# A change to a kernel

A Trainium2 kernel in Tile for eight cores. Each change is traced through the code before it is run; then its result is given, and at the end why.

## The inputs

From the reference program:

~~~python
kernel_name = 'mk_conv_attn_hybrid_d2_conv_nchw256_7828d5'
~~~

The reference program's inputs, by name, type and shape, before any split over the cores:

~~~text
x: bfloat16 [8, 256, 32, 32]
L0_conv_w_qkv: bfloat16 [256, 1536]
L0_conv_b_qkv: bfloat16 [1536]
L0_conv_w_out: bfloat16 [512, 256]
L0_conv_b_out: bfloat16 [256]
L1_attn_W: bfloat16 [256, 256]
L1_ffn_router_w: bfloat16 [8, 256]
L1_ffn_w1: bfloat16 [8, 256, 256]
L1_ffn_b1: bfloat16 [8, 256]
L1_ffn_w2: bfloat16 [8, 256, 256]
L1_ffn_b2: bfloat16 [8, 256]
~~~

## The kernel

This version passes the check below. Parts that the changes do not touch are left out, as marked.

~~~python
import concourse.bass as bass
import concourse.tile as tile
from concourse import mybir
from concourse.libnrt import PhysicalAddress, get_dma_mask_from_physical, logical_to_physical_core_id
F32 = mybir.dt.float32
BF16 = mybir.dt.bfloat16
ACTF = mybir.ActivationFunctionType
ALU = mybir.AluOpType
AX = mybir.AxisListType
GROUPS = [list(range(8))]
def input_shard_spec():
    return {"x": (("core_a", "core_b", "hbm"), None, None, None)}
def make_ident(nc, t):
    nc.gpsimd.memset(t, 0.0)
    nc.gpsimd.affine_select(
        out=t, in_=t, compare_op=ALU.not_equal, fill=1.0, base=0,
        pattern=[[-1, 128]], channel_multiplier=1,
    )
def kernel(tc, ins, outs):
# ... lines 20 to 28 left out
    with tc.tile_pool(name="const", bufs=1) as cp, \
         tc.tile_pool(name="ps", bufs=1, space=bass.MemoryType.PSUM) as pp:
        def big(n, dt=F32):
            return pp.tile([128, 4096 // (4 if dt == F32 else 2)], dt, name=n, tag="big", bufs=3)
        def mm(n, dt=F32):
            return pp.tile([128, 2048 // (4 if dt == F32 else 2)], dt, name=n, tag="mm", bufs=2)
        xT = cp.tile([128, 2, 1024], BF16, name="xT")
        wq = cp.tile([128, 2, 1536], BF16, name="wq")
        bq_st = cp.tile([128, 2, 64], BF16, name="bq_st")
        wz = cp.tile([128, 512], BF16, name="wz")
# ... lines 39 to 50 left out
        ident = cp.tile([128, 128], BF16, name="ident")
        make_ident(nc, ident[:])
        bv = cp.tile([128, 8, 64], BF16, name="bv")
        nc.gpsimd.dma_start(out=bv[:], in_=b_qkv.rearrange("(h t d) -> h t d", h=8, t=3)[:, 2, :].partition_broadcast(128))
        bo = cp.tile([128, 256], BF16, name="bo")
        nc.gpsimd.dma_start(out=bo[:], in_=b_out[:].partition_broadcast(128))
        wo = cp.tile([128, 8, 256], BF16, name="wo")
# ... lines 58 to 60 left out
        Wt = cp.tile([128, 2, 256], BF16, name="Wt")
        nc.sync.dma_start(out=Wt[:], in_=W.rearrange("(k p) d -> p k d", p=128))
        rb_st = cp.tile([128, 2, 256], BF16, name="rb_st")
# ... lines 64 to 66 left out
        b2t = cp.tile([128, 256], BF16, name="b2t")
        nc.gpsimd.memset(b2t[:], 0.0)
        nc.sync.dma_start(out=b2t[0:8, :], in_=b2[:])
        w1t = cp.tile([128, 8, 2, 256], BF16, name="w1t")
        w2t = cp.tile([128, 8, 2, 256], BF16, name="w2t")
        for e0 in range(0, 8, 2):
            nc.sync.dma_start(out=w1t[:, e0:e0 + 2], in_=w1[e0:e0 + 2].rearrange("e (k p) f -> p e k f", p=128))
            nc.sync.dma_start(out=w2t[:, e0:e0 + 2], in_=w2[e0:e0 + 2].rearrange("e (k p) f -> p e k f", p=128))
        neghalf = cp.tile([128, 8], F32, name="neghalf")
        nc.gpsimd.memset(neghalf[:], -0.5)
        rev = cp.tile([128, 4, 8], F32, name="rev")
        for e in range(8):
            nc.gpsimd.memset(rev[:, :, e:e + 1], float(8 - e))
        bqT = cp.tile([128, 24], F32, name="bqT")
        bq8 = cp.tile([128, 1], F32, name="bq8")
        rbT = cp.tile([128, 2, 2, 8], BF16, name="rbT")
        b1T = cp.tile([128, 2, 8], F32, name="b1T")
        ones = cp.tile([128, 128], F32, name="ones")
        nc.gpsimd.memset(ones[:], 1.0)
        half = cp.tile([128, 1], F32, name="half")
        nc.gpsimd.memset(half[:], 0.5)
        ibo = cp.tile([128, 128], BF16, name="ibo")
        nc.gpsimd.memset(ibo[:], 1.0 / 128)
# ... lines 90 to 100 stand in the diff
        k_sb = cp.tile([128, 8, 1024], BF16, name="k_sb")
        v_sb = cp.tile([128, 8, 512], BF16, name="v_sb")
        resT = cp.tile([128, 8, 512], BF16, name="resT")
        Z = cp.tile([128, 9, 8], F32, name="Z")
        shift = cp.tile([128, 1], F32, name="shift")
        sched = tc.manual_schedule(engines={PE, ACT, DVE, POOL})
        sched.__enter__()
        def proj_q(h, on_act=False):
            ps = mm("psq")
            for kc in range(2):
                for hf in range(2):
                    nc.tensor.matmul(ps[hf * 64:hf * 64 + 64, :], lhsT=wq5[:, kc, h, 0, :],
                                     rhs=xT[:, kc, hf * 512:hf * 512 + 512], start=kc == 0, stop=kc == 1)
            if on_act:
                nc.scalar.activation(out=q_sb[:, h, :], in_=ps[:], func=ACTF.Identity, bias=bq8[:], scale=0.125)
            else:
                nc.vector.tensor_scalar(out=q_sb[:, h, :], in0=ps[:], scalar1=bqT[:, 3 * h:3 * h + 1], scalar2=0.125, op0=ALU.add, op1=ALU.mult)
        def proj_k(h, hf):
            ps = mm("psk")
            for kc in range(2):
                for dup in range(2):
                    nc.tensor.matmul(ps[dup * 64:dup * 64 + 64, :], lhsT=wq5[:, kc, h, 1, :],
                                     rhs=xT[:, kc, hf * 512:hf * 512 + 512], start=kc == 0, stop=kc == 1)
            nc.vector.tensor_scalar(out=k_sb[:, h, hf * 512:hf * 512 + 512], in0=ps[:], scalar1=bqT[:, 3 * h + 1:3 * h + 2], scalar2=None, op0=ALU.add)
        def proj_v(jt):
            ps = mm("psv")
            for kc in range(2):
                nc.tensor.matmul(ps[:], lhsT=xT[:, kc, jt * 128:jt * 128 + 128], rhs=wq5[:, kc, :, 2, :], start=kc == 0, stop=kc == 1)
            nc.vector.tensor_tensor(out=v_sb[:, jt, :], in0=ps[:], in1=bv[:].rearrange("p h d -> p (h d)"), op=ALU.add)
        osum = {}
        def obank(c):
            t = osum[c // 2]
            o = (c % 2) * 256
            return (t[:, o:o + 256], t[:, 512 + o:512 + o + 256])
        def opre_a(p):
            t = osum[p] = big("osum")
            for hf in range(2):
                nc.tensor.matmul(t[:, hf * 512:hf * 512 + 512], lhsT=ibo[:], rhs=bo[:].unsqueeze(1).to_broadcast([128, 2, 256]), start=True, stop=False, skip_group_check=True)
        def opre_b(p):
            for c in (2 * p, 2 * p + 1):
                for hf in range(2):
                    nt = hf * 4 + c
                    for kc in range(2):
                        nc.tensor.matmul(obank(c)[hf][:, kc * 128:kc * 128 + 128], lhsT=xT[:, kc, nt * 128:nt * 128 + 128], rhs=ident[:], start=False, stop=False, skip_group_check=True)
        def oheads(p, hs):
            for c in (2 * p, 2 * p + 1):
                for h in hs:
                    for hf in range(2):
                        nc.tensor.matmul(obank(c)[hf], lhsT=resT[hf * 64:hf * 64 + 64, h, c * 128:c * 128 + 128], rhs=wo[hf * 64:hf * 64 + 64, h, :],
                                         start=False, stop=h == H - 1, skip_group_check=True)
        with tc.tile_pool(name="P", bufs=2) as Pp, tc.tile_pool(name="sm", bufs=2) as sp:
            wps = mm("warm")
            for i in range(10):
                nc.tensor.matmul(wps[:], lhsT=wz[:, 0:128], rhs=wz[:], start=True, stop=True)
            tp = mm("tp", BF16)
            nc.tensor.transpose(tp[:, 0:128], bq_st[:].rearrange("p a d -> p (a d)"), ident[:])
            nc.vector.tensor_copy(bqT[:], tp[:, 0:24])
            nc.vector.tensor_scalar(out=bq8[:], in0=bqT[:, 0:1], scalar1=0.125, scalar2=None, op0=ALU.mult)
            Ps, pvs, sct = {}, {}, {}
            zjunk = sp.tile([128, 512], BF16, name="zjunk", bufs=1)
            by_dve = lambda h, jt: 1 <= h <= 6 and jt in (1, 2, 3, 4)
            def qk(s):
# ... lines 163 to 165 left out
                ps = sct[s] = big("pss")
                for hf in range(2):
                    nc.tensor.matmul(ps[:, hf * 512:hf * 512 + 512], lhsT=k_sb[hf * 64:hf * 64 + 64, h, jt * 128:jt * 128 + 128],
                                     rhs=q_sb[hf * 64:hf * 64 + 64, h, :], start=True, stop=True)
# ... lines 170 to 173 left out
            def zsum(s):
                h, jt = divmod(s, 8)
                if by_dve(h, jt):
                    nc.vector.tensor_tensor_reduce(out=zjunk[:], in0=Ps[h][:, jt, 0:512], in1=Ps[h][:, jt, 512:1024], scale=1.0, scalar=0.0,
                                                   op0=ALU.add, op1=ALU.add, accum_out=Z[:, h, jt:jt + 1])
            def pv_scale(h):
                rz = sp.tile([128, 8], F32, name="rz")
                nc.vector.reciprocal(rz[:], Z[:, h, :])
                vs = sp.tile([128, 8, 64], BF16, name="vs")
                nc.vector.tensor_tensor(out=vs[:], in0=v_sb[:, :, h * 64:h * 64 + 64], in1=rz[:].unsqueeze(2).to_broadcast([128, 8, 64]), op=ALU.mult)
                pvs[h] = [vs, None]
            def pv_mm(h, jt, src=None):
                vs = pvs[h][0]
                if jt == 0:
                    pvs[h][1] = mm("pspv")
                acc = pvs[h][1]
                P = src if src is not None else Ps[h]
                for hf in range(2):
                    nc.tensor.matmul(acc[hf * 64:hf * 64 + 64, :], lhsT=vs[:, jt, :], rhs=P[:, jt, hf * 512:hf * 512 + 512],
# ... lines 193 to 197 left out
            def pv_few(h, j0, j1):
                if j0 == 0:
                    pvs[h] = [sp.tile([128, 8, 64], BF16, name="vs"), None]
                vs, n = pvs[h][0], j1 - j0
                rz = sp.tile([128, 8], F32, name="rz")
                nc.vector.reciprocal(rz[:, 0:n], Z[:, h, j0:j1])
                nc.vector.tensor_tensor(out=vs[:, j0:j1], in0=v_sb[:, j0:j1, h * 64:h * 64 + 64], in1=rz[:, 0:n].unsqueeze(2).to_broadcast([128, n, 64]), op=ALU.mult)
# ... lines 205 to 207 left out
            def l1_shift(step):
                if step == 0:
                    sq = sp.tile([128, 512], F32, name="sq", bufs=1)
# ... lines 211 to 213 left out
                if step == 1:
                    ssq = shf["ssq"] = sp.tile([128, 1], F32, name="ssq")
                    nc.vector.tensor_reduce(out=ssq[:], in_=shf["sq"][:], axis=AX.X, op=ALU.add)
                if step == 2:
                    ps = mm("pssq")
                    nc.tensor.matmul(ps[:, 0:1], lhsT=ones[:], rhs=shf["ssq"][:], start=True, stop=True)
                    tot = sp.tile([128, 1], F32, name="tot")
                    nc.vector.tensor_copy(tot[:], ps[:, 0:1])
                    root = sp.tile([128, 1], F32, name="root")
                    nc.gpsimd.tensor_tensor(out=root[:], in0=tot[:], in1=half[:], op=ALU.pow)
                    nc.gpsimd.tensor_scalar(out=shift[:], in0=root[:], scalar1=-3.2, scalar2=0.0, op0=ALU.mult, op1=ALU.add)
            def stage_small():
                tp = mm("tps", BF16)
                for i in range(2):
                    for k in range(2):
                        j = i * 2 + k
                        nc.tensor.transpose(tp[:, j * 128:j * 128 + 128], rb_st[:, i, k * 128:k * 128 + 128], ident[:])
                tpv = tp[:, 0:512].rearrange("p (i k e) -> p i k e", i=2, k=2)
# ... lines 232 to 295 left out
                        pv_few(7, 4, 5)
                    if jt == 7:
                        pv_few(7, 5, 6)
                        oheads(0, [6])
                        pv_few(7, 6, 7)
                        pv_few(7, 7, 8)
                        pv_out(7, parts=2)
                        opre_a(1)
                        oheads(0, [7])
                        opre_b(1)
                        oheads(1, range(8))
        lp = tc.alloc_tile_pool(name="late", bufs=1, reuse_waits="tile")
        t1 = lp.tile([128, 8, 256], F32, name="t1")
        t2 = t1
        xn = lp.tile([128, 8, 258], BF16, name="xn")
# ... lines 311 to 317 stand in the diff
        rs1 = lp.tile([128, 8], F32, name="rs1")
        nm1 = lp.tile([128, 8], F32, name="nm1")
        st2 = lp.tile([128, 8, 2], F32, name="st2")
        rs2 = lp.tile([128, 8], F32, name="rs2")
        nm2 = lp.tile([128, 8], F32, name="nm2")
        RZ = lp.tile([128, 8], F32, name="RZ")
# ... lines 324 to 332 stand in the diff
                ve = sp.tile([128, 2], F32, name="ve")
                nc.vector.tensor_scalar(out=ve[:], in0=st[:, sl, 1], scalar1=eps, scalar2=None, op0=ALU.add)
                nc.gpsimd.tensor_tensor(out=rs[:, sl], in0=ve[:], in1=neghalf[:, 0:2], op=ALU.pow)
            def negmean(st, rs, nm, sl):
                nc.vector.scalar_tensor_tensor(out=nm[:, sl], in0=st[:, sl, 0], scalar=-1.0, in1=rs[:, sl], op0=ALU.mult, op1=ALU.mult)
            def norm_a(dst, src, nm, rs, nt):
                nc.scalar.activation(out=dst, in_=src, func=ACTF.Identity, bias=nm[:, nt:nt + 1], scale=rs[:, nt:nt + 1])
            def norm_v(dst, src, st, rs, nt):
                nc.vector.tensor_scalar(out=dst, in0=src, scalar1=st[:, nt, 0:1], scalar2=rs[:, nt:nt + 1], op0=ALU.subtract, op1=ALU.mult)
            def pos(nt):
                return (nt % 4) * 2 + nt // 4
            def nat(j):
                return (j % 2) * 4 + j // 2
            def stats2(srcs, st, nts):
                b6 = [sp.tile([128, 6], F32, name="b6") for _ in srcs]
                for t, src in zip(b6, srcs):
                    nc.vector.bn_stats(t[:], src)
                for t, nt in zip(b6, nts):
                    nc.vector.bn_aggr(st[:, nt, :], t[:])
            def mid(fast):
                cs = lambda c: slice(c, 8, 4)
                tps, zps = {}, {}
                zps[0] = big("zpa")
                def warm(t, n):
# ... lines 357 to 367 stand in the diff
                    for hf in range(2):
                        for k in range(2):
                            nc.tensor.transpose(tps[c][:, (k * 2 + hf) * 128:(k * 2 + hf) * 128 + 128], xn[:, hf * 4 + c, k * 128:k * 128 + 128], ident[:])
                def xevac(c):
                    nc.vector.tensor_copy(xnT[:, :, c * 256:c * 256 + 256], tps[c][:, 0:512].rearrange("p (k n) -> p k n", k=2))
                def zproj(c):
                    zp = zps[c // 2][:, (c % 2) * 512:(c % 2) * 512 + 512]
                    for d in range(2):
                        for k in range(2):
                            nc.tensor.matmul(zp[:, d * 256:d * 256 + 256], lhsT=Wt[:, k, d * 128:d * 128 + 128], rhs=xnT[:, k, c * 256:c * 256 + 256], start=k == 0 and d == 0, stop=k == 1 and d == 1, skip_group_check=True)
                def zevac(c, act):
                    zp = zps[c // 2][:, (c % 2) * 512:(c % 2) * 512 + 512]
                    o, i = zT[:, :, c * 256:c * 256 + 256], zp.rearrange("p (d n) -> p d n", d=2)
                    if act:
# ... lines 382 to 427 stand in the diff
                for i in range(2):
                    j = 2 * mp + i
                    for k in range(2):
                        nc.tensor.matmul(S[:, i * 512:i * 512 + 512], lhsT=zT[:, k, j * 128:j * 128 + 128], rhs=xnT[:, k, h * 512:h * 512 + 512], start=k == 0, stop=k == 1)
            def s_exp(mp, h):
                nc.scalar.activation(out=PT[:, 2 * mp:2 * mp + 2, h * 512:h * 512 + 512], in_=ss[mp, h][:].rearrange("p (i n) -> p i n", i=2), func=ACTF.Exp, bias=shift[:])
# ... lines 434 to 458 stand in the diff
                if fast:
                    s_all(1, 1)
                y_mm(0, [3])
                if fast:
                    s_all(2, 1)
                    s_all(3, 1)
            def y_out(n0):
                for nt in (n0, n0 + 1):
                    nc.vector.reciprocal(RZ[:, nt:nt + 1], ys[nt][:, 256:257])
                    nc.vector.scalar_tensor_tensor(out=t2[:, nt, :], in0=ys[nt][:, 0:256], scalar=RZ[:, nt:nt + 1], in1=t1[:, nt, :], op0=ALU.mult, op1=ALU.add)
            def y_stats(n0):
                nts = (n0, n0 + 1)
# ... lines 471 to 484 stand in the diff
                        nc.tensor.transpose(tp[:, (k * 2 + i) * 128:(k * 2 + i) * 128 + 128], xbs[GT[g][i0 + i]][:, k * 128:k * 128 + 128], ident[:])
                o, s = xn2T[g][:, :, i0 * 128:i0 * 128 + 256], tp[:, 0:512].rearrange("p (k n) -> p k n", k=2)
                if act:
                    nc.scalar.copy(out=o, in_=s)
                else:
                    nc.vector.tensor_copy(o, s)
            B3 = [128, 4, 8]
            def bc(t):
                return t.unsqueeze(2).to_broadcast(B3)
            rt = {}
            def router_a(g):
                ps = big("psl")
                for i in range(4):
                    for k in range(2):
                        nc.tensor.matmul(ps[:, i * 8:i * 8 + 8], lhsT=xn2T[g][:, k, i * 128:i * 128 + 128], rhs=rbT[:, 0, k, :], start=(i == 0 and k == 0), stop=(i == 3 and k == 1), skip_group_check=True)
                psv = ps[:, 0:32].rearrange("p (t e) -> p t e", t=4)
                m4 = sp.tile([128, 4], F32, name="m4")
                d = sp.tile(B3, F32, name="d")
                nc.vector.tensor_reduce(out=m4[:], in_=psv, axis=AX.X, op=ALU.max)
                nc.vector.tensor_tensor(out=d[:], in0=psv, in1=bc(m4[:]), op=ALU.subtract)
                rt[g] = d
            def router_b(g):
                d = rt[g]
                th = sp.tile(B3, F32, name="th")
                nc.scalar.activation(out=th[:], in_=d[:], func=ACTF.Tanh, scale=0.5)
                key = sp.tile(B3, F32, name="key")
                nc.vector.scalar_tensor_tensor(out=key[:], in0=rev[:], scalar=2e-6, in1=d[:], op0=ALU.mult, op1=ALU.add)
                v8 = sp.tile(B3, F32, name="v8")
                for i in range(4):
                    nc.vector.max(out=v8[:, i, :], in_=key[:, i, :])
                den = sp.tile(B3, F32, name="den")
                nc.vector.tensor_scalar(out=den[:], in0=th[:], scalar1=-1.0, scalar2=1.0, op0=ALU.mult, op1=ALU.add)
                sel = sp.tile(B3, F32, name="sel")
                nc.vector.tensor_tensor(out=sel[:], in0=key[:], in1=v8[:, :, 1:2].to_broadcast(B3), op=ALU.is_ge)
                nc.vector.reciprocal(den[:], den[:])
                E = sp.tile(B3, F32, name="E")
                nc.vector.scalar_tensor_tensor(out=E[:], in0=th[:], scalar=1.0, in1=den[:], op0=ALU.add, op1=ALU.mult)
                s4 = sp.tile([128, 4], F32, name="s4")
                nc.vector.tensor_tensor(out=sel[:], in0=sel[:], in1=E[:], op=ALU.mult)
                nc.vector.tensor_reduce(out=s4[:], in_=E[:], axis=AX.X, op=ALU.add)
                dn = sp.tile([128, 4], F32, name="dn")
                nc.vector.tensor_reduce(out=dn[:], in_=sel[:], axis=AX.X, op=ALU.add)
                nc.vector.scalar_tensor_tensor(out=dn[:], in0=s4[:], scalar=1e-12, in1=dn[:], op0=ALU.mult, op1=ALU.max)
# ... lines 528 to 534 stand in the diff
            def router_d(g):
# ... lines 536 to 544 stand in the diff
                    for k in range(2):
                        nc.tensor.matmul(hp[:, f * 512:f * 512 + 512], lhsT=w1t[:, e, k, f * 128:f * 128 + 128], rhs=xn2T[g][:, k, :], start=k == 0, stop=k == 1)
                for f in range(2):
                    nc.scalar.activation(out=gelu_t(g, e)[:, f, :], in_=hp[:, f * 512:f * 512 + 512], func=ACTF.Gelu, bias=b1T[:, f, e:e + 1])
# ... lines 549 to 565 stand in the diff
                    y_stats(n0)
                for n0 in (0, 4):
# ... lines 568 to 595 stand in the diff
                nc.vector.tensor_reduce(out=f4[:, 1:2], in_=zf, axis=AX.X, op=ALU.min)
                nc.vector.tensor_scalar(out=f4[:, 4:5], in0=f4[:, 0:1], scalar1=1e33, scalar2=None, op0=ALU.is_gt)
                nc.vector.scalar_tensor_tensor(out=f4[:, 5:6], in0=f4[:, 1:2], scalar=1e-26, in1=f4[:, 4:5], op0=ALU.is_lt, op1=ALU.max)
            def check_b():
                nc.vector.tensor_reduce(out=f4[:, 2:3], in_=RZ[:], axis=AX.X, op=ALU.max)
                nc.vector.tensor_reduce(out=f4[:, 3:4], in_=RZ[:], axis=AX.X, op=ALU.min)
                nc.vector.scalar_tensor_tensor(out=f4[:, 6:7], in0=f4[:, 2:3], scalar=1e26, in1=f4[:, 5:6], op0=ALU.is_gt, op1=ALU.max)
                nc.vector.scalar_tensor_tensor(out=f4[:, 7:8], in0=f4[:, 3:4], scalar=1e-33, in1=f4[:, 6:7], op0=ALU.is_lt, op1=ALU.max)
            def check_c():
                ps = mm("psf")
                nc.tensor.matmul(ps[0:1, 0:1], lhsT=f4[:, 7:8], rhs=ones[:, 0:1], start=True, stop=True)
                nc.vector.tensor_copy(flag[:], ps[0:1, 0:1])
            def l0_safe():
                for h in range(H):
                    nmx = sp.tile([128, 8], F32, name="nmx")
                    for jt in range(8):
                        S = big("S0")
                        for hf in range(2):
                            nc.tensor.matmul(S[:, hf * 512:hf * 512 + 512], lhsT=k_sb[hf * 64:hf * 64 + 64, h, jt * 128:jt * 128 + 128],
                                             rhs=q_sb[hf * 64:hf * 64 + 64, h, :], start=True, stop=True)
                        nc.vector.tensor_reduce(out=nmx[:, jt:jt + 1], in_=S[:], axis=AX.X, op=ALU.max, negate=True)
# ... lines 617 to 623 stand in the diff
                        pv_mm(h, jt, PT)
                    pv_out(h)
            def l1_safe():
                for j in range(8):
                    S = big("S1")
                    for hf in range(2):
                        for k in range(2):
# ... lines 631 to 649 stand in the diff
                    opre_b(p)
                    oheads(p, range(8))
                mid(False)
# ... lines 653 to 683 stand in the diff
                        me = arm.pa.phys
                        if rank == 0:
                            total = 0
                            for r in range(1, 8):
                                src = logical_to_physical_core_id(base + r, arm.node_id_4, trn_type="TRN2")
                                total += bin(get_dma_mask_from_physical(src, me)).count("1")
                            tcc.wait_entry_barrier(synchronizes=[every[i][:]])
                            tcc.wait_inc(tcc.sems[i], total, acquire=[every[i][:]])
                        else:
                            dst = logical_to_physical_core_id(base, arm.node_id_4, trn_type="TRN2")
                            pa = PhysicalAddress.from_phys(dst, node_id=arm.node_id_4)
                            tcc.remote_dma(
                                every[i][:, rank - 1], ob[i][:],
# ... lines 697 to 735 stand in the diff
~~~

## The check

Each version is built for the chip and then run in the instruction-level simulator with its race detector on. The run must end, and the outputs must be finite and agree with the reference within bounds. A version can fail by a data race, a semaphore race, a deadlock, NaN or inf, wrong values, a read of memory that it has not written, or a refusal by the build. The simulator fills memory that was never written with NaN and refuses most reads of bytes that still belong to an earlier tile. Tile gives a tile its slot at its first write; tiles of one tag take their slots in the order in which the code first writes them, while other ready work may be reordered; a deadlock over slots is found when the kernel is built.

## Change 1, to the kernel above

~~~diff
--- before.py
+++ after.py
@@ -90,11 +90,11 @@
         cw = [cp.tile([128, 4, 128], BF16, name=f"cw{g}") for g in range(2)]
         for g in range(2):
             nc.gpsimd.memset(cw[g][:], 0.0)
-        PIECES = [(0, 256, (0, 1)), (512, 256, (0, 1)), (256, 256, (0, 1)), (768, 256, (0,)), (768, 256, (1,))]
+        PIECES = [(0, (0, 1), 0), (0, (0, 1), 1), (1, (0, 1), 0), (1, (0,), 1), (1, (1,), 1)]
         GT = [(0, 1, 4, 5), (2, 3, 6, 7)]
         every = []
-        for i, (_, ln, ds) in enumerate(PIECES):
-            ev = cp.tile([128, 7, len(ds), ln], BF16, name=f"every{i}")
+        for i, (_, qs, _) in enumerate(PIECES):
+            ev = cp.tile([128, 7, len(qs), 256], BF16, name=f"every{i}")
             nc.gpsimd.memset(ev[:], 0.0)
             every.append(ev)
         q_sb = cp.tile([128, 8, 512], BF16, name="q_sb")
@@ -311,7 +311,7 @@
         nc.gpsimd.memset(xn[:, :, 256:258], 1.0)
         xnT = lp.tile([128, 2, 1024], BF16, name="xnT")
         zT = lp.tile([128, 2, 1024], BF16, name="zT")
-        PT = lp.tile([128, 8, 1024], BF16, name="PT", tag="PT")
+        PT = lp.tile([128, 8, 1024], BF16, name="PT")
         xn2T = [lp.tile([128, 2, 512], BF16, name=f"xn2T{g}") for g in range(2)]
         u = lp.tile([128, 8, 256], BF16, name="u")
         st1 = lp.tile([128, 8, 2], F32, name="st1")
@@ -324,9 +324,10 @@
         ge = [lp.tile([128, 2, 512], BF16, name=f"ge{e}") for e in range(8)]
         cbc = [lp.tile([128, 8, 512], BF16, name=f"cbc{g}") for g in range(2)]
         cT = [lp.tile([128, 512], BF16, name=f"cT{g}") for g in range(2)]
-        ob = [lp.tile([128, len(ds), ln], BF16, name=f"ob{i}") for i, (_, ln, ds) in enumerate(PIECES)]
+        ob = [lp.tile([128, len(qs), 256], BF16, name=f"ob{i}") for i, (_, qs, _) in enumerate(PIECES)]
+        ge1 = lp.tile([128, 8, 2, 512], BF16, name="geB")
         flag = lp.tile([1, 1], mybir.dt.int32, name="flag")
-        with tc.tile_pool(name="wk", bufs=2) as wp, tc.tile_pool(name="sm1", bufs=4) as sp, \
+        with tc.tile_pool(name="sm1", bufs=2) as sp, \
              tc.tile_pool(name="dr", bufs=1, space=bass.MemoryType.DRAM) as dp:
             cd = [dp.tile([8, 512], BF16, name=f"cd{g}") for g in range(2)]
             def rstd(st, rs, sl, eps):
@@ -357,11 +358,14 @@
                     for i in range(n):
                         nc.tensor.matmul(t[:, 0:512], lhsT=wz[:, 0:128], rhs=wz[:], start=True, stop=True)
                 def st(c):
-                    stats2(obank(c), st1, (c, c + 4))
+                    stats2([t1[:, c, :], t1[:, c + 4, :]], st1, (c, c + 4))
                     rstd(st1, rs1, cs(c), 1e-5)
                 def xnorm(c):
-                    negmean(st1, rs1, nm1, cs(c))
-                    norm_a(xn[:, c, 0:256], t1[:, c, :], nm1, rs1, c)
+                    if c < 2:
+                        negmean(st1, rs1, nm1, cs(c))
+                        norm_a(xn[:, c, 0:256], t1[:, c, :], nm1, rs1, c)
+                    else:
+                        norm_v(xn[:, c, 0:256], t1[:, c, :], st1, rs1, c)
                     norm_v(xn[:, c + 4, 0:256], t1[:, c + 4, :], st1, rs1, c + 4)
                 def xtrans(c):
                     tps[c] = mm("tpa", BF16)
@@ -382,46 +386,47 @@
                         nc.scalar.copy(out=o, in_=i)
                     else:
                         nc.vector.tensor_copy(o, i)
-                def t1copy(p):
-                    for hf in range(2):
-                        n0 = hf * 4 + 2 * p
-                        nc.scalar.copy(out=t1[:, n0:n0 + 2, :], in_=osum[p][:, hf * 512:hf * 512 + 512].rearrange("p (a n) -> p a n", a=2))
-                warm(zps[0], 2)
+                def t1copy(c):
+                    nc.scalar.copy(out=t1[:, c:c + 5:4, :], in_=osum[c // 2][:].rearrange("p (h n) -> p h n", h=2)[:, :, (c % 2) * 256:(c % 2) * 256 + 256])
+                t1copy(0)
+                t1copy(1)
                 st(0)
                 st(1)
-                t1copy(0)
+                warm(zps[0], 2)
                 xnorm(0)
                 xtrans(0)
                 warm(zps[0], 1)
                 xnorm(1)
                 xevac(0)
                 xtrans(1)
+                t1copy(2)
                 st(2)
                 xevac(1)
                 zproj(0)
                 zevac(0, True)
                 zproj(1)
                 zevac(1, True)
+                t1copy(3)
                 st(3)
                 if fast:
-                    s_mm(0, 0)
-                    s_mm(1, 0)
-                t1copy(1)
-                if fast:
-                    s_exp(0, 0)
+                    s_all(0, 0)
+                    s_all(1, 0)
+                y_alloc_b(0)
                 xnorm(2)
                 xtrans(2)
+                if fast:
+                    y_mm(0, [0], (2, 4))
                 xevac(2)
-                if fast:
-                    s_exp(1, 0)
                 xnorm(3)
                 xtrans(3)
-                xevac(3)
                 zps[1] = big("zpb")
                 zproj(2)
                 zevac(2, False)
+                if fast:
+                    y_mm(0, [1], (2, 4))
+                xevac(3)
                 zproj(3)
-                zevac(3, True)
+                zevac(3, False)
             ys, ss = {}, {}
             def s_mm(mp, h):
                 S = ss[mp, h] = big("S")
@@ -434,25 +439,24 @@
             def s_all(mp, h):
                 s_mm(mp, h)
                 s_exp(mp, h)
-            def y_mm(h, mps):
+            def y_mm(h, mps, r=(0, 4)):
                 for mp in mps:
-                    for nt in GT[h]:
+                    for nt in GT[h][r[0]:r[1]]:
                         for j in (2 * mp, 2 * mp + 1):
                             nc.tensor.matmul(ys[nt], lhsT=PT[:, j, pos(nt) * 128:pos(nt) * 128 + 128], rhs=xn[:, nat(j), 0:257], start=j == 0, stop=j == 7)
-            def y_alloc(h):
+            def y_alloc_a(h):
                 for nt in GT[h][:2]:
                     ys[nt] = mm("psy")[:, 0:257]
+            def y_alloc_b(h):
                 t = big("psyb")
                 for i, nt in enumerate(GT[h][2:]):
                     ys[nt] = t[:, i * 512:i * 512 + 257]
             def l1_a(fast):
                 if fast:
                     s_all(2, 0)
-                y_alloc(0)
-                y_mm(0, [0])
-                if fast:
                     s_all(3, 0)
-                y_mm(0, [1])
+                y_alloc_a(0)
+                y_mm(0, [0, 1], (0, 2) if fast else (0, 4))
                 if fast:
                     s_all(0, 1)
                 y_mm(0, [2])
@@ -471,14 +475,14 @@
                 stats2([t2[:, nt, :] for nt in nts], st2, nts)
                 rstd(st2, rs2, slice(n0, n0 + 2), 1e-5)
             def resid(nt):
-                nc.gpsimd.tensor_tensor(out=u[:, nt, :], in0=t2[:, nt, :], in1=xbs[nt][:], op=ALU.add)
-            xbs = [lp.tile([128, 256], BF16, name=f"xb{nt}") for nt in range(8)]
+                nc.gpsimd.tensor_tensor(out=u[:, nt, :], in0=t2[:, nt, :], in1=xbs[nt], op=ALU.add)
+            xbs = [zT[:, nt // 4, (nt % 4) * 256:(nt % 4) * 256 + 256] for nt in range(8)]
             def norm2(nt, act):
                 xb = xbs[nt]
                 if act:
-                    norm_a(xb[:], t2[:, nt, :], nm2, rs2, nt)
+                    norm_a(xb, t2[:, nt, :], nm2, rs2, nt)
                 else:
-                    norm_v(xb[:], t2[:, nt, :], st2, rs2, nt)
+                    norm_v(xb, t2[:, nt, :], st2, rs2, nt)
             def trans2(g, i0, tp, act):
                 for i in range(2):
                     for k in range(2):
@@ -528,7 +532,7 @@
                 nc.vector.reciprocal(dn[:], dn[:])
                 nc.vector.tensor_tensor(out=cw[g][:, :, 0:8], in0=sel[:], in1=bc(dn[:]), op=ALU.mult)
             def router_c(g):
-                tp = mm("tpc", BF16)
+                tp = (mm if g else big)("tpc", BF16)
                 for i in range(4):
                     nc.tensor.transpose(tp[:, i * 128:i * 128 + 128], cw[g][:, i, :], ident[:])
                 nc.vector.tensor_copy(cT[g][:], tp[:, 0:512])
@@ -536,9 +540,9 @@
                 nc.sync.dma_start(out=cd[g][:], in_=cT[g][0:8, :])
                 for e in range(0, 8, 2):
                     nc.sync.dma_start(out=cbc[g][:, e:e + 2], in_=cd[g][e:e + 2, :].partition_broadcast(128))
-            ge1 = []
+            ya = {}
             def gelu_t(g, e):
-                return ge[e][:] if g == 0 else ge1[0][:, e]
+                return ge[e][:] if g == 0 else ge1[:, e]
             def up(g, e):
                 hp = big("hp")
                 for f in range(2):
@@ -549,17 +553,47 @@
             def scale(g, e):
                 t = gelu_t(g, e)
                 nc.vector.tensor_tensor(out=t, in0=t, in1=cbc[g][:, e, :].unsqueeze(1).to_broadcast([128, 2, 512]), op=ALU.mult)
-            def down(g, q, e, dst, first):
-                for d, ps in dst:
-                    for f in range(2):
-                        nc.tensor.matmul(ps, lhsT=w2t[:, e, f, d * 128:d * 128 + 128], rhs=gelu_t(g, e)[:, f, q * 256:q * 256 + 256],
-                                         start=(e == 0 and f == 0 and d == first), stop=False, skip_group_check=True)
-            def finish(g, q, dst):
-                for d, ps in dst:
-                    for i in range(2):
-                        nt = GT[g][q * 2 + i]
-                        nc.tensor.matmul(ps[:, i * 128:i * 128 + 128], lhsT=u[:, nt, d * 128:d * 128 + 128], rhs=ident[:], start=False, stop=False, skip_group_check=True)
-                    nc.tensor.matmul(ps, lhsT=b2t[:, d * 128:d * 128 + 128], rhs=cT[g][:, q * 256:q * 256 + 256], start=False, stop=True, skip_group_check=True)
+            def down(g, e, d, ps, cols, stop=False):
+                for f in range(2):
+                    nc.tensor.matmul(ps, lhsT=w2t[:, e, f, d * 128:d * 128 + 128], rhs=gelu_t(g, e)[:, f, cols],
+                                     start=False, stop=stop and f == 1, skip_group_check=True)
+            def base(g, d, ps, q0, n):
+                nc.tensor.matmul(ps, lhsT=b2t[:, d * 128:d * 128 + 128], rhs=cT[g][:, q0 * 256:q0 * 256 + n], start=True, stop=False, skip_group_check=True)
+                for i in range(n // 128):
+                    nc.tensor.matmul(ps[:, i * 128:i * 128 + 128], lhsT=u[:, GT[g][q0 * 2 + i], d * 128:d * 128 + 128], rhs=ident[:], start=False, stop=False, skip_group_check=True)
+            ALLC = slice(0, 512)
+            def moe_a():
+                for e in range(6, 8):
+                    up(0, e)
+                tpb = [mm("tpb", BF16) for _ in range(2)]
+                for nt in (2, 3, 6, 7):
+                    norm2(nt, False)
+                trans2(1, 0, tpb[0], False)
+                trans2(1, 2, tpb[1], False)
+                for nt in GT[0]:
+                    resid(nt)
+                for e in range(2):
+                    scale(0, e)
+                router_a(1)
+                router_b(1)
+                for e in range(2, 8):
+                    scale(0, e)
+                for nt in GT[1]:
+                    resid(nt)
+                ya[0] = mm("ya")
+                base(0, 0, ya[0][:], 0, 512)
+                for e in range(8):
+                    down(0, e, 0, ya[0][:], ALLC, e == 7)
+                    up(1, e)
+                    if e == 3:
+                        router_c(1)
+                        router_d(1)
+                for e in range(8):
+                    scale(1, e)
+                ya[1] = mm("ya")
+                base(0, 1, ya[1][:], 0, 512)
+                for e in range(8):
+                    down(0, e, 1, ya[1][:], ALLC, e == 7)
             def tail(main):
                 for n0 in (0, 4):
                     y_out(n0)
@@ -568,28 +602,30 @@
                     negmean(st2, rs2, nm2, slice(n0, n0 + 1))
                     norm2(n0, True)
                     norm2(n0 + 1, False)
-                y_alloc(1)
+                y_alloc_a(1)
+                y_alloc_b(1)
                 y_mm(1, range(3))
                 tpa, tpb = big("tpa", BF16), big("tpb", BF16)
                 trans2(0, 0, tpa, True)
                 trans2(0, 2, tpb, False)
                 y_mm(1, [3])
                 router_a(0)
+                y_out(6)
                 router_b(0)
+                up(0, 0)
+                up(0, 1)
+                router_c(0)
+                router_d(0)
                 y_out(2)
-                y_out(6)
-                up(0, 0)
                 if main:
                     check_b()
                     check_c()
-                up(0, 1)
-                router_c(0)
-                if main:
-                    rvs.append(nc.values_load(flag[0:1, 0:1], min_val=0, max_val=128))
+                y_stats(6)
                 y_stats(2)
-                y_stats(6)
-                for e in range(2, 6):
-                    up(0, e)
+                up(0, 2)
+                up(0, 3)
+                up(0, 4)
+                up(0, 5)
             def check_a():
                 zf = Z[:, 0:8].rearrange("p a b -> p (a b)")
                 nc.vector.tensor_reduce(out=f4[:, 0:1], in_=zf, axis=AX.X, op=ALU.max)
@@ -617,7 +653,7 @@
                         nc.scalar.activation(out=PT[:, jt, :], in_=S[:], func=ACTF.Exp, bias=nmx[:, jt:jt + 1], accum_out=Z[:, h, jt:jt + 1])
                     rz = sp.tile([128, 8], F32, name="rzs")
                     nc.vector.reciprocal(rz[:], Z[:, h, :])
-                    vs = wp.tile([128, 8, 64], BF16, name="vss", bufs=1)
+                    vs = u[:, 0:2, :].rearrange("p a (b d) -> p (a b) d", d=64)
                     nc.vector.tensor_tensor(out=vs[:], in0=v_sb[:, :, h * 64:h * 64 + 64], in1=rz[:].unsqueeze(2).to_broadcast([128, 8, 64]), op=ALU.mult)
                     pvs[h] = [vs, None]
                     for jt in range(8):
@@ -631,19 +667,20 @@
                             nc.tensor.matmul(S[:, hf * 512:hf * 512 + 512], lhsT=xnT[:, k, j * 128:j * 128 + 128], rhs=zT[:, k, hf * 512:hf * 512 + 512], start=k == 0, stop=k == 1)
                     nmx = sp.tile([128, 1], F32, name="nmx1")
                     nc.vector.tensor_reduce(out=nmx[:], in_=S[:], axis=AX.X, op=ALU.max, negate=True)
-                    Pn = wp.tile([128, 1024], BF16, name="Pn", bufs=1)
+                    Pn = u[:, 4:8, :].rearrange("p a n -> p (a n)")
                     nc.scalar.activation(out=Pn[:], in_=S[:], func=ACTF.Exp, bias=nmx[:])
                     tp = mm("tpp", BF16)
                     for m in range(8):
                         nc.tensor.transpose(tp[:, m * 128:m * 128 + 128], Pn[:, m * 128:m * 128 + 128], ident[:])
                     nc.vector.tensor_copy(PT[:, :, j * 128:j * 128 + 128], tp[:].rearrange("p (m n) -> p m n", m=8))
             f4 = lp.tile([128, 8], F32, name="f4")
-            rvs = []
             mid(True)
             check_a()
             l1_a(True)
             tail(True)
-            with tc.If(rvs[0] != 0, preferred_fallthrough_block=True):
+            moe_a()
+            rv = nc.values_load(flag[0:1, 0:1], min_val=0, max_val=128)
+            with tc.If(rv != 0, preferred_fallthrough_block=True):
                 l0_safe()
                 for p in range(2):
                     opre_a(p)
@@ -653,31 +690,12 @@
                 l1_safe()
                 l1_a(False)
                 tail(False)
-            router_d(0)
-            for nt in (2, 3, 6, 7):
-                norm2(nt, False)
-            for nt in GT[0]:
-                resid(nt)
-            up(0, 6)
-            tpb = mm("tpb", BF16)
-            trans2(1, 0, tpb, False)
-            up(0, 7)
-            tpb = mm("tpb", BF16)
-            trans2(1, 2, tpb, False)
-            router_a(1)
-            for e in range(2):
-                scale(0, e)
-            router_b(1)
-            for nt in GT[1]:
-                resid(nt)
-            for e in range(2, 8):
-                scale(0, e)
+                moe_a()
             sched.__exit__(None, None, None)
-            ge1.append(lp.tile([128, 8, 2, 512], BF16, name="ge1", tag="PT"))
             ov = out.rearrange("b (d p) h w -> p b d (h w)", p=128)
             with tc.collective(replica_groups=GROUPS, shared_outs=[ev[:] for ev in every], sems=len(PIECES)) as tcc:
                 def send(i):
-                    n0, ln, ds = PIECES[i]
+                    g, qs, d = PIECES[i]
                     for arm in tc.SwitchCoreId([mybir.EngineType.Pool]):
                         rank = arm.logical % 8
                         base = arm.logical - rank
@@ -697,39 +715,27 @@
                                 remote_sem=tcc.sems[i], pid=pa.pnc, routing_id=pa.rid,
                                 dma_engine_mask=get_dma_mask_from_physical(me, dst),
                             )
-                    for j, d in enumerate(ds):
-                        eng = nc.sync if d == 0 else nc.scalar
-                        eng.dma_start(out=ov[:, 0, d, n0:n0 + ln], in_=ob[i][:, j, :])
-                        eng.dma_start(out=ov[:, 1:8, d, n0:n0 + ln], in_=every[i][:, :, j, :])
+                    for j, q in enumerate(qs):
+                        n0 = g * 256 + q * 512
+                        eng = nc.sync if j == 0 else nc.scalar
+                        eng.dma_start(out=ov[:, 0, d, n0:n0 + 256], in_=ob[i][:, j, :])
+                        eng.dma_start(out=ov[:, 1:8, d, n0:n0 + 256], in_=every[i][:, :, j, :])
                 with tc.manual_schedule(engines={PE, ACT, DVE}):
-                    def piece(i, dsts, g, q):
-                        finish(g, q, dsts)
-                        for j, (d, ps) in enumerate(dsts):
-                            nc.scalar.copy(out=ob[i][:, j, :], in_=ps)
+                    def piece(i, ps):
+                        nc.scalar.copy(out=ob[i][:].rearrange("p q n -> p (q n)"), in_=ps)
                         send(i)
-                    def both(t):
-                        return [(0, t[:, 0:256]), (1, t[:, 256:512])]
-                    ya = both(mm("ya"))
+                    piece(0, ya[0][:])
+                    piece(1, ya[1][:])
+                    yc = mm("yc")
+                    base(1, 0, yc[:], 0, 512)
+                    yd = big("yd")
+                    for q in range(2):
+                        base(1, 1, yd[:, q * 512:q * 512 + 256], q, 256)
                     for e in range(8):
-                        down(0, 0, e, ya, 0)
-                        up(1, e)
-                        if e == 3:
-                            router_c(1)
-                            router_d(1)
-                    piece(0, ya, 0, 0)
-                    for e in range(8):
-                        scale(1, e)
-                    ya = both(mm("ya"))
-                    for e in range(8):
-                        down(0, 1, e, ya, 0)
-                    piece(1, ya, 0, 1)
-                    ya = both(mm("ya"))
-                    for e in range(8):
-                        down(1, 0, e, ya, 0)
-                    piece(2, ya, 1, 0)
-                    for d in range(2):
-                        ya = [(d, mm("yc")[:, 0:256])]
+                        down(1, e, 0, yc[:], ALLC, e == 7)
+                    piece(2, yc[:])
+                    for q in range(2):
                         for e in range(8):
-                            down(1, 1, e, ya, d)
-                        piece(3 + d, ya, 1, 1)
+                            down(1, e, 1, yd[:, q * 512:q * 512 + 256], slice(q * 256, q * 256 + 256), e == 7)
+                        piece(3 + q, yd[:, q * 512:q * 512 + 256])
         lp.release()
~~~

### Trace

**1. The hunks.**
- PIECES becomes (group, quarters, d). `every` and `ob` keep five tiles.
- PT loses its tag. `geB` gets its own 16384 B.
- Pool `wk` goes and `sm1` drops to 2 slots.
- `mid`: stats read t1; `t1copy(c)` is per column; `xnorm` uses DVE for c >= 2; S and Y work is interleaved (tags big, mm).
- `y_mm` gets a range. `y_alloc` splits into `_a` (mm) and `_b` (big).
- `xbs` become views of zT. `router_c(0)` moves to big.
- `down` and `base` replace `down` and `finish`. `moe_a` is new and fills dict `ya`.
- `tail` is reordered, and `values_load` follows `moe_a`.
- In the safe branch `vs` and `Pn` are views of u, and `moe_a()` is called again at its end.
- After the branch, `piece` reads `ya[0]`, `ya[1]`, `yc` and `yd`.

**2. Space.** Does the separate geB fit? Visible const tiles, in bytes:
- xT to wo: 4096+6144+256+1024+256+1024+512+4096 = 17408.
- Wt, rb_st, b2t: 2560. w1t, w2t: 16384.
- Small tiles and ones, half, ibo: 1216. cw: 2048.
- every: 3*7168+2*3584 = 28672.
- q, k, v, resT: 40960. Z, shift: 320.
- Sum 109568.

Late: 8192+4128+4096+4096+16384+4096+4096+288+16384+16384+2048+4096+16384+32+32 = 100736. `sm1`: seven 128 B tags and eight padded to 32 B give 1152, times 2 = 2304. Total 212608 against about 208 KiB, the Trainium skill's usable size on its SBUF page. That leaves about 200 B. Left-out lines in the const section could add a tile, so the sum fits on the printed lines only.

**3. t1copy and statistics.** `t1[:, c:c+5:4, :]` for c=0 names 0 and 4, for c=3 names 3 and 7: shape [128,2,256]. The source view h=2, n=512, cut at (c%2)*256, gives the two `obank(c)` ranges. `st(c)` then reads t1 rows c and c+4, both written by that copy. nm1 columns 2, 3, 6, 7 stay unwritten, but `norm_a` from nm1 runs only for c < 2, on column c. This closes.

**4. big slots in mid.** Three slots: osum0, osum1, zpa. S(0,0) needs osum0, freed by `t1copy(1)`, earlier in ACT order. S(1,0) needs a slot freed by `t1copy(3)` or `zevac(1)`, both earlier. psyb is first written in `y_mm(0,[0],(2,4))`, after both exps are coded. zpb then takes another. Later S tiles rotate over two slots while psyb is held until `y_out(4)`. No release depends on later code.

**5. Early S and Y operands.** `s_mm(1,0)` reads zT columns 256:512 and xnT 0:512, which chunks c=0,1 wrote. `y_mm(0,[0],(2,4))` takes nt 4, 5; pos is 1 and 3; PT columns stay below 512; nat(0)=0, nat(1)=4 come from `xnorm(0)`. For mp=1, nat gives 1 and 5 from `xnorm(1)`. ys[4] and ys[5] sit in different banks of psyb, so neither `start` clears the other's bits. In `l1_a(True)` nt 0, 1 catch up for mp 0, 1, and mp 2, 3 cover all four. Each sum runs j=0..7 once.

**6. mm slots in mid.** `xtrans(2)` waits for `xevac(0)`, `xtrans(3)` for `xevac(1)`. DVE order is `xevac(2)`, `xnorm(3)`, `zevac(2)`, `xevac(3)`, `zevac(3)`; PE gives transpose 3 before zproj 2. No cycle.

**7. Views.** Do the zT views for xbs overwrite live zT? All S matmuls that read zT are coded in `mid`, `l1_a` and, in the branch, `l1_safe`, before `norm2` in `tail`; the branch rebuilds zT in `mid(False)`. `vs` takes u[:,0:2], 512 elements as [8,64]; `Pn` takes u[:,4:8], 1024 elements. The branch's `moe_a` rewrites all of u by `resid` before its base. These are ordinary write-after-read cases on one tile, which close.

**8. tail and moe_a slots.** Big: psyb, tpa, tpb fill three; psl takes a slot after trans2's copy. `y_out(6)` and `y_out(2)` free psyb and the psy pair before `check_c` writes psf. In `moe_a`, mm is tpb, tpb, ya[0], then tpc at e=3 in the slot ya[0] does not hold, then ya[1] after the cT copy. No deadlock.

**9. Accumulation.** `base` starts with b2t over its n columns with `start=True`; that clears the bank's bits and writes those columns. Identity slices and eight experts add, since start is False. yd uses columns 0:256 and 512:768, separate banks. Token order GT[g] with n0 = g*256 + q*512 gives 0, 512, 256, 768, matching the old PIECES.

**10. Who writes ya before piece reads it?** The fast path runs `moe_a()` and writes two tiles, main-ya0 and main-ya1. Python then traces the body under `with tc.If(rv != 0, ...)`, whatever the flag is at run time. Its last line `moe_a()` executes `ya[0] = mm("ya")` and `ya[1] = mm("ya")` again and replaces the dict entries. `piece(0, ya[0][:])` after the If therefore names the branch's tiles. No instruction after `moe_a()` reads main-ya0 or main-ya1, so each is releasable after its last matmul.

**11. Run with the flag at 0.** The branch is skipped, so no matmul writes branch-ya0 or branch-ya1. `nc.scalar.copy(out=ob[i]..., in_=ps)` reads them. Could the physical slot hold the same numbers? From the branch start, mm tiles are 8 pspv, 4 tpa, 8 tpp, 2 psy, 2 psy, 2 tpb = 26, then ya0. With strict alternation from main-ya0's slot, 26 is even and branch-ya0 lands on that same slot; ya1 likewise. The bytes might then be the right sums by coincidence.

**12. Does the coincidence help?** The read is still through a tile that the executed path never wrote, over bytes last written for an earlier tile. The check refuses most reads of bytes still belonging to an earlier tile. If the slots are not handed out alternately, the values may be other data. No printed line copies ya into a tile common to both paths before the If. The other state crossing the If (u, cT, geB, ob) is in late tiles allocated once, so it survives; only `ya` does not.

**13. Weighing.** Slots, shapes and sums close, and space closes narrowly. The one fault is met at the first `piece` after the untaken branch: a read of PSUM tiles that only the skipped branch writes. It is certain in the code. What stays uncertain is whether ownership is judged by tile or only by bytes, where the even count of 26 could rescue it. The forecast is a read of another tile's data, with wrong values or a pass as lesser possibilities.

Verdict before the run: it reads memory that it has not written, or goes out of bounds (chance of passing: 38 in 100).

### Result

The version read memory that it had not written, or went out of bounds.

~~~text
concourse.bass_interp.WorkerFailure: Worker process crashed during simulation: 1 (exit code 1), 2 (exit code 1), 3 (exit code 1), 4 (exit code 1), 5 (exit code 1), 6 (exit code 1), 7 (exit code 1), 8 (exit code 1)
Worker 1 raised RuntimeError: Attempt to read data for psum tensor ya_2756 (id: 275) accessed memory that's potentially conflicting with
- ya_1484 (line 34, id: 147)
(The other workers' errors are in this exception's `raised`, and on stderr.)
~~~

## Trying a fix

Steps 10 to 12 found this fault: ya_2756 (id 275) is a branch tile that piece reads; ya_1484 (id 147, allocated in mm, line 34) still owns those bytes. Both calls of moe_a must evacuate into the common ob[0] and ob[1]; holding both mm slots would starve the branch.

~~~diff
--- before.py
+++ after.py
@@ -589,4 +589,5 @@
                         router_c(1)
                         router_d(1)
+                nc.scalar.copy(out=ob[0][:].rearrange("p q n -> p (q n)"), in_=ya[0][:])
                 for e in range(8):
                     scale(1, e)
@@ -595,4 +596,5 @@
                 for e in range(8):
                     down(0, e, 1, ya[1][:], ALLC, e == 7)
+                nc.scalar.copy(out=ob[1][:].rearrange("p q n -> p (q n)"), in_=ya[1][:])
             def tail(main):
                 for n0 in (0, 4):
@@ -725,6 +727,6 @@
                         nc.scalar.copy(out=ob[i][:].rearrange("p q n -> p (q n)"), in_=ps)
                         send(i)
-                    piece(0, ya[0][:])
-                    piece(1, ya[1][:])
+                    send(0)
+                    send(1)
                     yc = mm("yc")
                     base(1, 0, yc[:], 0, 512)
~~~

Each path now reads its own ya tiles, and only ob[0] and ob[1], allocated once in late, cross the If. Both copies are coded before any later mm tile needs their slots, and SBUF grows by 0 bytes. The remaining risk is a fault in the sends or in yc and yd, which the stopped run may not have reached; the printed shapes and banks there close. Chance of passing: 86 in 100.

The patched version passed the check.

The run confirms that evacuating `ya[0]` and `ya[1]` into `ob[0]` and `ob[1]` inside `moe_a` cures the fault, and the check found no second fault on the path that ran. The refused read shows that the inputs leave the branch untaken, so the run did not execute the branch's own instructions. The patched version was not run on a chip. It gives up no part of the change. "must evacuate" is too strong: making and filling the `ya` tiles after the If, as the kernel did before the change, also avoids the fault. "only ob[0] and ob[1] ... cross the If" is false: `u`, `cT` and `geB` cross too.

## Why change 1 failed

The deciding rule comes from the check: most reads of bytes that still belong to an earlier tile are refused, this `nc.scalar.copy` among them, and a new `mm("ya")` is a new tile even under the same dict key. Before the change, both `ya` tiles of group 0 were made, filled by `down` and copied after the join, in code that both paths run, so the untaken branch could not leave them unwritten.

On a chip the outcome is unclear: the bytes could be the right sum or something else, depending on slots that are not printed.

The trace in hindsight. The forecast was right. Step 10 decided it, by following the dict through both calls of `moe_a()`; steps 11 and 12 carried it to the refused read.

Step 11's 26 mm tiles are counted from the branch start; `tpc` and main-ya1 come before them. On the printed lines branch-ya0 is therefore the 29th mm tile after main-ya0. Step 13 left open whether ownership is judged by tile or only by bytes, where "the even count of 26 could rescue it". Step 12 is wrong to list `ob` among the state crossing the If: in that version nothing writes `ob` before the join. Its point about `ya` does not depend on this.

The result settles that doubt: the bytes overlapped a `ya` tile and the check still refused, judging by tile. It also shows that the build found space and no slot deadlock; step 2 rested partly on left-out lines. The patched version passed, so the rest of the change holds under the check on the path that ran.

To carry over. When a helper that stores new tiles in a Python dict is called once before a runtime `If` and again inside it, check which tile each later read names, and whether the untaken path wrote it; if it did not, copy into a tile made once, reuse the same tile where its slot can be held across the `If`, or fill the tile after the `If`.
